# FFN hidden activations: fp16 high/low split moved into the quantiser, with 16-bit PE transposes into PSUM

A Trainium2 kernel in raw Bass, reviewed for correctness before it was run.

## The reference

~~~python
import numpy as np
import jax
import jax.numpy as jnp
def _softmax(x, axis=-1):
    return jax.nn.softmax(x, axis=axis)
def _gelu(x):
    return jax.nn.gelu(x, approximate=True)
def _silu(x):
    return jax.nn.silu(x)
def _sigmoid(x):
    return jax.nn.sigmoid(x)
def _layernorm(x, axis=-1, eps=1e-05):
    m = jnp.mean(x, axis=axis, keepdims=True)
    v = jnp.var(x, axis=axis, keepdims=True)
    return (x - m) / jnp.sqrt(v + eps)
def _scatter_add(tgt, idx, src, axis=0):
    return tgt.at[idx].add(src)
def _segment_sum(src, seg, n):
    return jax.ops.segment_sum(src, seg, n)
kernel_name = 'mk_early_fusion_d1_tok_img1024_r4_decdab'
def setup_inputs(seed: int=0):
    np.random.seed(seed)
    _w = jnp.asarray
    def _rec_inputs():
        import jax
        import jax.numpy as jnp
        _rk = jax.random.key(seed)
        x = 0.000106427 + 1.00001 * jax.random.normal(jax.random.fold_in(_rk, 1), (16, 3, 256, 256), jnp.float32)
        txt = 10 + 3.92921 * jax.random.normal(jax.random.fold_in(_rk, 2), (16, 512, 256), jnp.float32)
        return (x, txt)
    x, txt = _rec_inputs()
    def _L0_tok_setup():
        import jax, jax.numpy as jnp
        import numpy as np
        C = 3
        def _sobel_kernels():
            sx = jnp.array([[-1.0, 0.0, 1.0], [-2.0, 0.0, 2.0], [-1.0, 0.0, 1.0]], dtype=jnp.float32)
            sy = jnp.array([[1.0, 2.0, 1.0], [0.0, 0.0, 0.0], [-1.0, -2.0, -1.0]], dtype=jnp.float32)
            kx = jnp.broadcast_to(sx, (C, 1, 3, 3))
            ky = jnp.broadcast_to(sy, (C, 1, 3, 3))
            return (kx, ky)
        def _dwconv(x, k):
            return jax.lax.conv_general_dilated(x, k, window_strides=(1, 1), padding='SAME', dimension_numbers=('NCHW', 'OIHW', 'NCHW'), feature_group_count=C)
        key = jax.random.key(seed)
        x = jax.random.normal(key, (16, C, 256, 256), dtype=jnp.float32)
        return {'x': x}
    _L0_tok_all = _L0_tok_setup()
    _L0_tok_in = {k: v for k, v in _L0_tok_all.items() if k in ()}
    del _L0_tok_all
    def _L0_attn_setup():
        import jax, jax.numpy as jnp
        import numpy as np
        B, S, D = (2, 1024, 256)
        HEADS = 16
        HEAD_DIM = D // HEADS
        SCALE = HEAD_DIM ** 0.5
        key = jax.random.key(seed)
        kx, kq, kk, kv, ko = jax.random.split(key, 5)
        std = 1.0 / np.sqrt(D).astype(np.float32)
        x = jax.random.normal(kx, (B, S, D), dtype=jnp.float32)
        Wq = jax.random.normal(kq, (D, D), dtype=jnp.float32) * std
        Wk = jax.random.normal(kk, (D, D), dtype=jnp.float32) * std
        Wv = jax.random.normal(kv, (D, D), dtype=jnp.float32) * std
        Wo = jax.random.normal(ko, (D, D), dtype=jnp.float32) * std
        return {'x': x, 'Wq': Wq, 'Wk': Wk, 'Wv': Wv, 'Wo': Wo}
    _L0_attn_all = _L0_attn_setup()
    _L0_attn_in = {k: v for k, v in _L0_attn_all.items() if k in ('Wq', 'Wk', 'Wv', 'Wo')}
    del _L0_attn_all
    def _L0_ffn_setup():
        import jax, jax.numpy as jnp
        import numpy as np
        BLOCK = 16
        _GRID = jnp.array([0.0, 0.5, 1.0, 1.5, 2.0, 3.0, 4.0, 6.0], dtype=jnp.float32)
        _MID = jnp.array([0.25, 0.75, 1.25, 1.75, 2.5, 3.5, 5.0], dtype=jnp.float32)
        def fp4_quant_dequant(x):
            shape = x.shape
            xb = x.reshape(shape[:-1] + (shape[-1] // BLOCK, BLOCK))
            scale = jnp.max(jnp.abs(xb), axis=-1, keepdims=True) / 6.0
            scale = jnp.maximum(scale, jnp.float32(1e-12))
            xn = xb / scale
            idx = jnp.searchsorted(_MID, jnp.abs(xn))
            q = _GRID[idx] * jnp.sign(xn) * scale
            return q.reshape(shape)
        def fp4_linear(x, w):
            xq = fp4_quant_dequant(x)
            wq = fp4_quant_dequant(w)
            return jnp.einsum('bsk,nk->bsn', xq, wq)
        key = jax.random.key(seed)
        k1, k2, k3, k4 = jax.random.split(key, 4)
        H, I = (256, 704)
        x = jax.random.normal(k1, (4, 1024, H), dtype=jnp.float32)
        w_gate = jax.random.normal(k2, (I, H), dtype=jnp.float32) * 0.02
        w_up = jax.random.normal(k3, (I, H), dtype=jnp.float32) * 0.02
        w_down = jax.random.normal(k4, (H, I), dtype=jnp.float32) * 0.02
        return {'x': x, 'w_gate': w_gate, 'w_up': w_up, 'w_down': w_down}
    _L0_ffn_all = _L0_ffn_setup()
    _L0_ffn_in = {k: v for k, v in _L0_ffn_all.items() if k in ('w_gate', 'w_up', 'w_down')}
    del _L0_ffn_all
    return {'x': x, 'txt': txt, 'L0_attn_Wq': _L0_attn_in['Wq'], 'L0_attn_Wk': _L0_attn_in['Wk'], 'L0_attn_Wv': _L0_attn_in['Wv'], 'L0_attn_Wo': _L0_attn_in['Wo'], 'L0_ffn_w_gate': _L0_ffn_in['w_gate'], 'L0_ffn_w_up': _L0_ffn_in['w_up'], 'L0_ffn_w_down': _L0_ffn_in['w_down']}
def reference(x, txt, L0_attn_Wq, L0_attn_Wk, L0_attn_Wv, L0_attn_Wo, L0_ffn_w_gate, L0_ffn_w_up, L0_ffn_w_down):
    import jax
    import jax.numpy as jnp
    def _L0_tok_ref(x):
        import jax, jax.numpy as jnp
        import numpy as np
        C = 3
        def _sobel_kernels():
            sx = jnp.array([[-1.0, 0.0, 1.0], [-2.0, 0.0, 2.0], [-1.0, 0.0, 1.0]], dtype=jnp.float32)
            sy = jnp.array([[1.0, 2.0, 1.0], [0.0, 0.0, 0.0], [-1.0, -2.0, -1.0]], dtype=jnp.float32)
            kx = jnp.broadcast_to(sx, (C, 1, 3, 3))
            ky = jnp.broadcast_to(sy, (C, 1, 3, 3))
            return (kx, ky)
        def _dwconv(x, k):
            return jax.lax.conv_general_dilated(x, k, window_strides=(1, 1), padding='SAME', dimension_numbers=('NCHW', 'OIHW', 'NCHW'), feature_group_count=C)
        kx, ky = _sobel_kernels()
        Ix = _dwconv(x, kx)
        Iy = _dwconv(x, ky)
        G = jnp.hypot(Ix, Iy)
        return jnp.sum(G, axis=1)
    def _L0_attn_ref(x, Wq, Wk, Wv, Wo):
        import jax, jax.numpy as jnp
        import numpy as np
        B, S, D = (2, 1024, 256)
        HEADS = 16
        HEAD_DIM = D // HEADS
        SCALE = HEAD_DIM ** 0.5
        q = x @ Wq
        k = x @ Wk
        v = x @ Wv
        energy = jnp.einsum('bid,bjd->bij', q, k) * SCALE
        attn = jax.nn.softmax(energy, axis=-1)
        out = jnp.einsum('bij,bjd->bid', attn, v)
        return out @ Wo
    def _L0_ffn_ref(x, w_gate, w_up, w_down):
        import jax, jax.numpy as jnp
        import numpy as np
        BLOCK = 16
        _GRID = jnp.array([0.0, 0.5, 1.0, 1.5, 2.0, 3.0, 4.0, 6.0], dtype=jnp.float32)
        _MID = jnp.array([0.25, 0.75, 1.25, 1.75, 2.5, 3.5, 5.0], dtype=jnp.float32)
        def fp4_quant_dequant(x):
            shape = x.shape
            xb = x.reshape(shape[:-1] + (shape[-1] // BLOCK, BLOCK))
            scale = jnp.max(jnp.abs(xb), axis=-1, keepdims=True) / 6.0
            scale = jnp.maximum(scale, jnp.float32(1e-12))
            xn = xb / scale
            idx = jnp.searchsorted(_MID, jnp.abs(xn))
            q = _GRID[idx] * jnp.sign(xn) * scale
            return q.reshape(shape)
        def fp4_linear(x, w):
            xq = fp4_quant_dequant(x)
            wq = fp4_quant_dequant(w)
            return jnp.einsum('bsk,nk->bsn', xq, wq)
        gate = fp4_linear(x, w_gate)
        y = fp4_linear(x, w_up)
        h = jax.nn.silu(gate) * y
        return fp4_linear(h, w_down)
    h = _L0_tok_ref(x)
    h = jnp.concatenate([h, txt], axis=1)
    h = h + _L0_attn_ref(_layernorm(h, axis=-1), L0_attn_Wq, L0_attn_Wk, L0_attn_Wv, L0_attn_Wo)
    h = h + _L0_ffn_ref(_layernorm(h, axis=-1), L0_ffn_w_gate, L0_ffn_w_up, L0_ffn_w_down)
    return h
_drawn_inputs = setup_inputs
def setup_inputs(seed=0):
    import zlib
    import numpy as np
    out = dict(_drawn_inputs(seed))
    spreads = {}
    factors = {'L0_ffn_w_gate': 8.0, 'L0_ffn_w_up': 8.0, 'L0_ffn_w_down': 8.0}
    for name, (base, spread) in spreads.items():
        noise = np.random.default_rng([zlib.crc32(name.encode()), seed]).standard_normal(out[name].shape)
        drawn = base * np.exp(spread * noise) if base else spread * noise
        out[name] = jnp.asarray(drawn.astype(out[name].dtype))
    for name, factor in factors.items():
        out[name] = (out[name] * factor).astype(out[name].dtype)
    return out
~~~

## The kernel before

This version passed the check below.

Parts that the change does not touch are left out, as marked.

~~~python
from contextlib import ExitStack
import concourse.bass as bass
from concourse import mybir
F32 = mybir.dt.float32
F16 = mybir.dt.float16
BF16 = mybir.dt.bfloat16
U16 = mybir.dt.uint16
U32 = mybir.dt.uint32
ALU = mybir.AluOpType
ACT = mybir.ActivationFunctionType
AX = mybir.AxisListType
P = 128
TILES = 6
PAIRS = TILES // 2
D = 256
KT = D // P
S = TILES * P
IMG_TOKENS = 2 * P
CH = 3
ROWS = 4
PADW = D + 2
INNER = 704
HALF = INNER // 2
KC = 6
CHUNKS = [c * P for c in range(KC - 1)] + [INNER - P]
OVERLAP = KC * P - INNER
BLK = 16
PBLK = 2 * D // BLK
FBLK = INNER // BLK
WROWS = 88
WGRP = INNER // WROWS
EPS = 1e-5
SCALE = 4.0
GRID_MAX = 6.0
SCALE_MIN = 1e-12
TIE_DOWN = 1.0 + 2.0 ** -22
MAGIC = 96.0
EXP_HI = 0x7F80
EXP_BITS = 0x7F800000
TINY = 1e-30
SIZE_DOWN = 2.0 ** -12
PREP = [1, 2, 0]
def early_fusion_kernel(nc, x, txt, Wq, Wk, Wv, Wo, w_gate, w_up, w_down, out):
    B = x.shape[0]
    N = B * PAIRS
    with ExitStack() as ctx:
        def sb(name, shape, dt=F32):
            return ctx.enter_context(nc.sbuf_tensor(name, shape, dt))
        def ps(name, shape):
            return ctx.enter_context(nc.psum_tensor(name, shape, F32))
        def sem(name):
            return ctx.enter_context(nc.semaphore(name))
        ident = sb("ident", [P, P])
        ones = sb("ones", [P, P])
        neg_ident = sb("neg_ident", [P, P], F16)
        half_pow = sb("half_pow", [P, 2])
        img = sb("img", [P, CH, ROWS, D])
        vsum = sb("vsum", [P, CH, 2, D])
        smooth = sb("smooth", [P, CH, 2, PADW])
        vdiff = sb("vdiff", [P, CH, 2, PADW])
        hsum = sb("hsum", [P, CH, 2, D])
        grad = sb("grad", [P, 2, CH, 2, D])
# ... lines 63 to 68 left out
        xn = sb("xn", [P, 2, D])
        xnT = sb("xnT", [P, 2, 2, KT, S], F16)
        yT = sb("yT", [P, 2, 2, KT, S], F16)
        vo = sb("vo", [P, 2, 2, TILES, D], F16)
        negmax = sb("negmax", [P, 2])
        rowsum = sb("rowsum", [P, 2])
        rinv = sb("rinv", [P, 2])
        prob = sb("prob", [P, 2, S])
        probT = sb("probT", [P, 2, 2, S], F16)
        h1 = sb("h1", [P, 2, TILES, D])
        stats2 = sb("stats2", [P, 2, 6])
# ... lines 80 to 83 left out
        pair_v = sb("pair_v", [P, 2 * D])
        pair_r = sb("pair_r", [P, 3, 2 * D], BF16)
        pair_s = sb("pair_s", [P, 4, PBLK])
        xqT = sb("xqT", [P, PAIRS, 2, 2, KT, P], F16)
        gated = sb("gated", [P, 2, INNER])
        ffn_v = sb("ffn_v", [P, 2, INNER])
        ffn_r = sb("ffn_r", [P, 3, INNER], BF16)
        ffn_s = sb("ffn_s", [P, 2, 5, FBLK])
        row_s = sb("row_s", [P, 2, 2])
        down_s = sb("down_s", [P, 2])
        hqT = sb("hqT", [P, 2, KC, P], F16)
        res = sb("res", [P, PAIRS, 2, D])
        qk = sb("qk", [P, 2, KT, D], F16)
        vw = sb("vw", [P, 2, KT, D], F16)
        gT = sb("gT", [P, 2, KT, INNER], F16)
        uT = sb("uT", [P, 2, KT, INNER], F16)
        dT = sb("dT", [P, 2, KC, D], F16)
        w_size = sb("w_size", [P, 5, 2])
        neg_qk = sb("neg_qk", [P, 1])
# ... lines 103 to 110 left out
        wscale = sb("wscale", [P, 4, WGRP * D // BLK])
        energy = ps("energy", [P, 2, 512])
        gu = ps("gu", [P, 2, 512])
        turn = ps("turn", [P, 2, 512])
        rows = ps("rows", [P, 2, 512])
        energy_flat = energy[:, :, :].rearrange("p a b -> p (a b)")[:, 0:S]
        turn_flat = turn[:, :, :].rearrange("p a b -> p (a b)")[:, 0:S]
        attn_w_loaded = sem("attn_w_loaded")
        ffn_w_loaded = sem("ffn_w_loaded")
        img_loaded = sem("img_loaded")
        text_loaded = [sem("text_loaded_a"), sem("text_loaded_b")]
        out_stored = [sem(f"out_stored_{q}") for q in range(PAIRS)]
        consts_ready = sem("consts_ready")
        zeros_ready = sem("zeros_ready")
        w_turned = sem("w_turned")
# ... lines 126 to 180 left out
        gated_ready = sem("gated_ready")
        ffn_scaled = sem("ffn_scaled")
        ffn_arg = sem("ffn_arg")
        ffn_rounded = sem("ffn_rounded")
        ffn_quantised = sem("ffn_quantised")
        hq_turned = sem("hq_turned")
        hq_hi = sem("hq_hi")
        hq_rest = sem("hq_rest")
        hq_lo = sem("hq_lo")
        down_ready = sem("down_ready")
        down_taken = sem("down_taken")
        pool_step = sem("pool_step")
        vec_step = sem("vec_step")
        def there(J, off, n=N):
            return not isinstance(J, int) or 0 <= J + off < n
        def has_batch(b):
            return not isinstance(b, int) or 0 <= b < B
        FIRST = -5
        LOOP0 = PAIRS * 2
        TURNS = (N - 4 - LOOP0) // (PAIRS * 2)
        LOOP1 = LOOP0 + TURNS * PAIRS * 2
        END = N + 5
        WEIGHT_STEPS = {-5: ("attention", 0), -3: ("scale", 0), -2: ("turn", 0), -1: ("scale", 1), 0: ("turn", 1),
                        1: ("scale", 2), 2: ("turn", 2)}
        ROUND_IN = {-2: 0, 0: 1, 2: 2}
        def run(eng, slot, weight, around=None):
            for J in range(FIRST, LOOP0):
                slot(J, J // PAIRS, J % PAIRS, J // PAIRS % 2)
# ... lines 209 to 222 left out
        WEIGHTS = ((WROWS, WGRP * D), (WROWS, WGRP * D), (P, KT * INNER))
        TURN_A = 3
        block = ctx.enter_context(nc.Block())
        @block.sync
        def _(sp):
# ... lines 228 to 244 left out
            def slot(J, b, j, par):
                part = (j + 1) % PAIRS
                if part < 2 and there(J, 4):
# ... lines 248 to 252 left out
                    sp.dma_start(h[:, (par + dp) % 2, 2 + 2 * part:4 + 2 * part, :],
                                 txt[bt].rearrange("(p r) d -> p r d", p=P)[:, 2 * part:2 * part + 2, :])\
                        .then_inc(text_loaded[part], 16)
                if j == 0 and has_batch(b + 2):
                    sp.wait_ge(vdiff_ready, b + 2)
# ... lines 258 to 267 left out
            def weight(what, n):
                if what == "attention":
                    sp.wait_ge(w_product, 2)
                    load_ffn_weight(0)
                elif what == "turn" and n < 2:
                    load_ffn_weight(n + 1)
            run(sp, slot, weight)
            for q in range(PAIRS):
                sp.wait_ge(out_stored[q], 16 * B)
        @block.gpsimd
        def _(pool):
            nc.gpsimd.memset(ident[:], 0.0).then_inc(pool_step, 1)
            pool.wait_ge(pool_step, 1)
            nc.gpsimd.affine_select(out=ident[:], in_=ident[:], compare_op=ALU.not_equal, fill=1.0, base=0,
                                    pattern=[[-1, P]], channel_multiplier=1).then_inc(pool_step, 1)
            nc.gpsimd.memset(half_pow[:], -0.5)
            nc.gpsimd.memset(ones[:], 1.0)
            pool.wait_ge(pool_step, 2)
            nc.gpsimd.tensor_scalar(neg_ident[:], ident[:], -1.0, 0.0, ALU.mult, ALU.add).then_inc(consts_ready, 1)
            def times_blocks(o, a, s):
                n = s.shape[-1]
                return nc.gpsimd.tensor_tensor(o.rearrange("p (n k) -> p n k", k=BLK),
                                               a.rearrange("p (n k) -> p n k", k=BLK),
                                               s.unsqueeze(2).broadcast_to([o.shape[0], n, BLK]), ALU.mult)
            def weight(what, n):
                parts, cols = WEIGHTS[n]
                w, s = wbuf[0:parts, 0:cols], wscale[0:parts, :, 0:cols // BLK]
                if what == "scale":
                    pool.wait_ge(w_scaled, n + 1)
                    times_blocks(w, w, s[:, 3]).then_inc(w_arg, 1)
                if what == "round":
                    pool.wait_ge(w_rounded, n + 1)
                    times_blocks(w, wr[0:parts, 0, 0:cols], s[:, 1]).then_inc(w_quantised, 1)
            def ffn_arg_of(f, t):
                pool.wait_ge(ffn_scaled, 2 * f + t + 1)
                times_blocks(ffn_v[:, t], gated[:, t], ffn_s[:, t, 3]).then_inc(ffn_arg, 1)
            def ffn_value_of(f, t):
                pool.wait_ge(ffn_rounded, 2 * f + t + 1)
                times_blocks(ffn_v[:, t], ffn_r[:, 2], ffn_s[:, t, 4]).then_inc(ffn_quantised, 1)
            def slot(J, b, j, par):
                if there(J, -4):
                    ffn_arg_of(J - 4, 1)
                if j == 1 and has_batch(b + 1):
                    pool.wait_ge(rooted, b + 1 + 1)
                    nc.gpsimd.tensor_tensor(grad[:, 0, 0], grad[:, 0, 0], grad[:, 0, 1], ALU.add)\
                        .then_inc(channel_sum, 1)
                    pool.wait_ge(channel_sum, 2 * (b + 1) + 1)
                    nc.gpsimd.tensor_tensor(grad[:, 0, 0], grad[:, 0, 0], grad[:, 0, 2], ALU.add)\
                        .then_inc(channel_sum, 1)
                if there(J, -4):
                    ffn_value_of(J - 4, 1)
                if there(J, -1):
                    pool.wait_ge(ln2_var, J - 1 + 1)
                    nc.gpsimd.tensor_tensor(rstd2[:], var2[:, 3], half_pow[:], ALU.pow).then_inc(ln2_rstd, 1)
                if there(J, -1):
                    pool.wait_ge(pair_scaled, J - 1 + 1)
                    times_blocks(pair_v[:], pair_x[:], pair_s[:, 3]).then_inc(pair_arg, 1)
                if there(J, 4):
                    pool.wait_ge(ln1_var, J + 4 + 1)
                    nc.gpsimd.tensor_tensor(rstd[:], var[:, 3], half_pow[:], ALU.pow).then_inc(ln1_rstd, 1)
                if isinstance(J, int) and J in ROUND_IN:
                    weight("round", ROUND_IN[J])
# ... lines 330 to 342 left out
                if there(J, -1):
                    pool.wait_ge(pair_rounded, J - 1 + 1)
                    times_blocks(pair_v[:], pair_r[:, 2], pair_s[:, 1]).then_inc(pair_quantised, 1)
                if there(J, -3):
                    ffn_arg_of(J - 3, 0)
                if j == 0 and has_batch(b + 1):
                    pool.wait_ge(squared, 2 * (b + 1) + 2)
                    nc.gpsimd.tensor_tensor(grad[:, 0], grad[:, 0], grad[:, 1], ALU.add).then_inc(square_sum, 1)
                if j == 1 and has_batch(b + 2):
                    nc.gpsimd.tensor_tensor(vdiff[:, :, :, 1:D + 1], img[:, :, 2:4, :], img[:, :, 0:2, :],
                                            ALU.subtract).then_inc(vdiff_ready, 1)
                if j == 2 and has_batch(b + 2):
                    bs = b + 2
# ... lines 356 to 358 left out
                    nc.gpsimd.tensor_tensor(grad[:, 0], smooth[:, :, :, 2:PADW], smooth[:, :, :, 0:D],
                                            ALU.subtract).then_inc(grad_x, 1)
                if there(J, -3):
                    ffn_value_of(J - 3, 0)
            run(pool, slot, weight)
        @block.scalar
        def _(act):
            def weight(what, n):
                if what == "attention":
                    for n in range(TURN_A):
                        act.wait_ge(w_turned, n + 1)
                        nc.scalar.copy(wT[:, n].rearrange("p k n -> p (k n)"), turn[:, n % 2, :]).then_inc(w_hi, 1)
                    for n in range(2):
                        act.wait_ge(w_product, n + 1)
# ... lines 373 to 375 left out
                if what == "turn":
                    for k in range(KT):
                        act.wait_ge(w_turned, TURN_A + n * KT + k + 1)
                        if n < 2:
                            nc.scalar.copy((gT, uT)[n][:, 0, k].rearrange("p (a b) -> p a b", a=2),
                                           turn[:, :, 0:HALF]).then_inc(w_hi, 1)
                        else:
                            nc.scalar.copy(dT[:, 0, :, k * P:(k + 1) * P],
                                           turn_flat.rearrange("p (c n) -> p c n", c=KC)).then_inc(w_hi, 1)
            def turned_copy(dst, src, ready, n, done):
                act.wait_ge(ready, n)
                nc.scalar.copy(dst, src).then_inc(done, 1)
            def slot(J, b, j, par):
# ... lines 389 to 397 left out
                    nc.scalar.activation(gated[:, t, a * HALF:(a + 1) * HALF], gu[:, 0, 0:HALF], ACT.Silu,
                                         scale=w_size[:, 2, 0:1]).then_inc(silu_ready, 1)
                def square(g):
                    act.wait_ge(grad_scale, b + 1 + 1)
                    nc.scalar.activation(grad[:, g], grad[:, g], ACT.Square, scale=grad_size[:, 3:4])\
                        .then_inc(squared, 1)
                hq = [hqT[:, part].rearrange("p k t -> p (k t)") for part in range(2)]
                prep, dp = PREP[j], 1 - par
                tok = slice(prep * 2 * P, (prep + 1) * 2 * P)
                if there(J, -4):
                    turned_copy(hq[0], turn_flat, hq_turned, 2 * (J - 4) + 1, hq_hi)
                if there(J, 0):
                    exp(0)
                if there(J, -4):
                    turned_copy(hq[1], turn_flat, hq_rest, 2 * (J - 4) + 1, hq_lo)
                if there(J, -2):
                    turned_copy(xqT[:, (j - 2) % PAIRS, 0].rearrange("p a k t -> p (a k t)"), turn[:, 0, :],
                                xq_turned, J - 2 + 1, xq_hi)
                if there(J, 3):
                    turned_copy(xnT[:, dp, 0, :, tok], turn[:, 1, :].rearrange("p (k t) -> p k t", k=KT),
                                xn_turned, J + 3 + 1, xn_hi)
                if j == 0 and has_batch(b + 1):
                    for g, made in enumerate((grad_x, grad_y)):
                        act.wait_ge(made, b + 1 + 1)
                        if g:
                            act.wait_ge(grad_abs, 2 * (b + 1) + 1)
                        nc.scalar.activation(smooth[:, :, :, 1:D + 1], grad[:, g], ACT.Abs, scale=SIZE_DOWN,
                                             accum_out=grad_size[:, g:g + 1]).then_inc(grad_abs, 1)
                if there(J, 0):
                    exp(1)
                if there(J, -4):
                    turned_copy(hq[0], turn_flat, hq_turned, 2 * (J - 4) + 2, hq_hi)
                if there(J, -3):
                    silu(0, 0)
                if there(J, -4):
                    turned_copy(hq[1], turn_flat, hq_rest, 2 * (J - 4) + 2, hq_lo)
                if there(J, 3):
                    turned_copy(yT[:, dp, 0, :, tok], rows[:, 1, :].rearrange("p (k t) -> p k t", k=KT),
                                y_ready, J + 3 + 1, y_hi)
                    turned_copy(vo[:, dp, 0, 2 * prep:2 * prep + 2].rearrange("p a n -> p (a n)"), rows[:, 0, :],
                                vo_ready, J + 3 + 1, vo_hi)
                if there(J, 0):
                    turned_copy(probT[:, 0, 0], turn_flat, prob_turned, 2 * J + 1, prob_hi)
                if there(J, -3):
                    silu(0, 1)
                if there(J, 0):
                    turned_copy(probT[:, 0, 1], turn_flat, prob_rest, 2 * J + 1, prob_lo)
                if j == 0 and has_batch(b + 1):
                    square(0)
                if there(J, 0):
                    turned_copy(probT[:, 1, 0], turn_flat, prob_turned, 2 * J + 2, prob_hi)
                if j == 0 and has_batch(b + 1):
                    square(1)
# ... lines 451 to 461 left out
        def _(pe):
# ... lines 463 to 468 left out
            def flip(src, dst, first):
                return nc.tensor.matmul(dst, src, ident[0:src.shape[0], 0:src.shape[0]], start=first, stop=True,
                                        is_transpose=True, skip_group_check=True)
            def flip_row(src, starts):
                for c, s in enumerate(starts):
                    last = flip(src[:, s:s + P], turn_flat[:, c * P:(c + 1) * P], c % 4 == 0)
                return last
            def take_hi(hi):
                for lo_, hi_ in ((0, 512), (512, S)):
                    last = nc.tensor.matmul(turn_flat[:, lo_:hi_], neg_ident[:], hi[:, lo_:hi_], start=False,
                                            stop=True, skip_group_check=True)
                return last
            def spread(n, parts):
                pe.wait_ge(w_diag, n + 1)
                mm(turn[:, 0, 0:parts], ones[0:parts, :], diag[0:parts, 0:parts], True, True).then_inc(w_spread, 1)
            def turn_free(J):
                if J >= 0:
                    pe.wait_ge(prob_lo, 2 * J + 2)
                else:
                    pe.wait_ge(xn_lo, J + 3 + 1)
            def weight(what, n):
                if what == "attention":
                    pe.wait_ge(consts_ready, 1)
                    pe.wait_ge(attn_w_loaded, 64)
                    for n in range(TURN_A):
                        if n > 1:
                            pe.wait_ge(w_hi, n - 1)
                        for m in range(KT):
                            for k in range(KT):
                                last = flip(w_in[:, n, k, m * P:(m + 1) * P],
                                            turn[:, n % 2, (m * KT + k) * P:(m * KT + k + 1) * P], m + k == 0)
                        last.then_inc(w_turned, 1)
                    pe.wait_ge(w_hi, TURN_A)
                    for n, (lhs, rhs) in enumerate(((wT[:, 0], wT[:, 1]), (wT[:, 2], w_in[:, 3]))):
                        for k in range(KT):
                            for m in range(KT):
# ... lines 505 to 531 left out
            def slot(J, b, j, par):
                def energies(t):
# ... lines 534 to 536 left out
                    else:
                        pe.wait_ge(y_lo, J - j + PAIRS)
                        if not isinstance(J, int) or J > 0:
                            pe.wait_ge(max_ready, 2 * J)
                    for bank, (lo_, hi_) in enumerate(((0, 512), (512, S))):
                        for k in range(KT):
                            last = mm3(energy[:, bank, 0:hi_ - lo_],
                                       [yT[:, par, q, k, tile * P:(tile + 1) * P] for q in range(2)],
                                       [xnT[:, par, q, k, lo_:hi_] for q in range(2)], k == 0, k == KT - 1)
                    last.then_inc(energy_ready, 1)
                def turn_prob(t):
                    pe.wait_ge(exp_ready, 2 * J + t + 1)
                    if t:
                        pe.wait_ge(prob_lo, 2 * J + 1)
                    elif there(J, -4):
                        pe.wait_ge(hq_lo, 2 * (J - 4) + 2)
                    flip_row(prob[:, t], range(0, S, P)).then_inc(prob_turned, 1)
                def rest_prob(t):
                    pe.wait_ge(prob_hi, 2 * J + t + 1)
                    take_hi(probT[:, t, 0]).then_inc(prob_rest, 1)
                def attend(a, ap, t, bank):
                    pe.wait_ge(prob_lo, 2 * a + t + 1)
# ... lines 559 to 562 left out
                def gate_up(t, a):
# ... lines 564 to 566 left out
                    if not isinstance(f, int) or f > 0 or t + a > 0:
                        pe.wait_ge(gated_ready, 4 * f + 2 * t + a)
                    for n, w in enumerate((gT, uT)):
                        for k in range(KT):
                            last = mm3(gu[:, n, 0:HALF], [xqT[:, (j - 3) % PAIRS, q, t, k, :] for q in range(2)],
                                       [w[:, q, k, a * HALF:(a + 1) * HALF] for q in range(2)],
                                       k == 0, k == KT - 1)
                    last.then_inc(gate_up_ready, 1)
                def turn_hq(f, t):
                    pe.wait_ge(ffn_quantised, 2 * f + t + 1)
                    flip_row(ffn_v[:, t], CHUNKS).then_inc(hq_turned, 1)
                def rest_hq(f, t):
                    pe.wait_ge(hq_hi, 2 * f + t + 1)
                    take_hi(hqT[:, 0].rearrange("p k t -> p (k t)")).then_inc(hq_rest, 1)
                def down(f, t, bank):
                    pe.wait_ge(hq_lo, 2 * f + t + 1)
                    for c in range(KC):
                        last = mm3(rows[:, bank, 0:D], [hqT[:, q, c, :] for q in range(2)],
                                   [dT[:, q, c, :] for q in range(2)], c == 0, c == KC - 1)
                    last.then_inc(down_ready, 1)
                prep, dp = PREP[j], 1 - par
                if there(J, 0):
                    energies(0)
                if there(J, -4):
                    if there(J, -1):
                        pe.wait_ge(prob_lo, 2 * (J - 1) + 2)
                    else:
                        pe.wait_ge(hq_lo, 2 * (J - 5) + 2)
                    turn_hq(J - 4, 0)
                if there(J, -1):
                    if there(J, -5):
                        pe.wait_ge(down_taken, 2 * (J - 5) + 2)
                    else:
                        pe.wait_ge(y_lo, J - 1 + 4)
                    attend(J - 1, par if j else 1 - par, 1, 1)
                if there(J, -4):
                    rest_hq(J - 4, 0)
                if there(J, 0):
                    energies(1)
                if there(J, -2) or there(J, 3):
                    if there(J, -4):
                        pe.wait_ge(hq_lo, 2 * (J - 4) + 1)
                    elif there(J, -1):
                        pe.wait_ge(prob_lo, 2 * (J - 1) + 2)
                if isinstance(J, int) and J in ROUND_IN:
                    pe.wait_ge(w_scaled, ROUND_IN[J] + 1)
                if there(J, -2):
                    pe.wait_ge(pair_quantised, J - 2 + 1)
                    for a in range(2):
                        for k in range(KT):
                            i = a * KT + k
                            last = flip(pair_v[:, i * P:(i + 1) * P], turn[:, 0, i * P:(i + 1) * P], i == 0)
                    last.then_inc(xq_turned, 1)
                if there(J, 3):
# ... lines 621 to 623 left out
                    for k in range(KT):
                        for a in range(2):
                            i = k * 2 + a
                            last = flip(xn[:, a, k * P:(k + 1) * P], turn[:, 1, i * P:(i + 1) * P], i == 0)
                    last.then_inc(xn_turned, 1)
                if there(J, -3) and not there(J, 0):
# ... lines 630 to 637 left out
                        pe.wait_ge(xn_lo, J + 3 + 1)
                    if there(J, -2):
                        pe.wait_ge(xq_lo, J - 2 + 1)
                    turn_hq(J - 4, 1)
                if there(J, -3) and there(J, 0):
                    gate_up(0, 0)
                if there(J, -4):
                    rest_hq(J - 4, 1)
                if there(J, 3):
                    pe.wait_ge(xn_lo, J + 3 + 1)
                    if there(J, -1):
                        pe.wait_ge(attn_taken, 2 * (J - 1) + 2)
                    elif there(J, 2):
                        pe.wait_ge(y_lo, J + 3)
# ... lines 652 to 707 left out
        def _(dve):
# ... lines 709 to 713 left out
            def step_now():
                return step[0] + step[1]
            def settle(mark=None):
                dve.wait_ge(vec_step, step_now() if mark is None else mark)
            def block_max(src, s):
                return tick(nc.vector.tensor_reduce(s, src.rearrange("p (n k) -> p n k", k=BLK), AX.X, ALU.max,
# ... lines 720 to 742 left out
            def lo_part(dst, src, hi, ready, n, done):
                dve.wait_ge(ready, n)
                nc.vector.tensor_tensor(dst, src, hi, ALU.subtract).then_inc(done, 1)
            def size_of(n, parts):
                nc.vector.tensor_scalar(diag[0:parts, 0:parts], ident[0:parts, 0:parts], wmax[0:parts, 0:1], None,
                                        ALU.mult).then_inc(w_diag, 1)
                dve.wait_ge(w_spread, n + 1)
                tick(nc.vector.tensor_reduce(wmax[:, 1:2], turn[:, 0, 0:parts], AX.X, ALU.max))
                settle()
                tick(nc.vector.tensor_scalar(w_size[:, n, 0:1].bitcast(U32), wmax[:, 1:2].bitcast(U32), EXP_BITS,
                                             None, ALU.bitwise_and))
                settle()
                tick(nc.vector.tensor_scalar(w_size[:, n, 0:1], w_size[:, n, 0:1], TINY, None, ALU.max))
                settle()
                tick(nc.vector.reciprocal(w_size[:, n, 1:2], w_size[:, n, 0:1]))
            for edge in (img[:, :, 0, :], img[:, :, ROWS - 1, :], smooth[:, :, :, 0:1], smooth[:, :, :, D + 1:PADW],
                         vdiff[:, :, :, 0:1], vdiff[:, :, :, D + 1:PADW]):
                nc.vector.memset(edge, 0.0).then_inc(zeros_ready, 1)
            dve.wait_ge(zeros_ready, 6)
            dve.wait_ge(consts_ready, 1)
            def weight(what, n):
                if what == "attention":
                    for n, w in enumerate((qk, vw)):
                        dve.wait_ge(w_copied, n + 1)
                        tick(nc.vector.tensor_reduce(wmax[:, 0:1], wprod, AX.X, ALU.max, apply_absolute_value=True))
                        settle()
                        size_of(n, P)
                        settle()
                        hi = w[:, 0].rearrange("p k n -> p (k n)")
                        tick(nc.vector.tensor_scalar(hi, wprod, w_size[:, n, 1:2], None, ALU.mult))
                        settle()
                        nc.vector.scalar_tensor_tensor(w[:, 1].rearrange("p k n -> p (k n)"), wprod,
                                                       w_size[:, n, 1:2], hi, ALU.mult, ALU.subtract)\
                            .then_inc(w_lo, 1)
                    tick(nc.vector.tensor_scalar(neg_qk[:], w_size[:, 0, 0:1], -SCALE, None, ALU.mult))
                parts, cols = WEIGHTS[n]
                w, s, r = wbuf[0:parts, 0:cols], wscale[0:parts, :, 0:cols // BLK], wr[0:parts, :, 0:cols]
# ... lines 780 to 795 left out
                if what == "turn":
# ... lines 797 to 805 left out
                    if n == 2:
                        dve.wait_ge(w_lo, 2 + 3 * KT)
                        for part in range(2):
                            nc.vector.memset(dT[0:OVERLAP, part, KC - 1, :], 0.0).then_inc(zeros_ready, 1)
            def half_moments(st, v, mark):
                settle(mark)
# ... lines 812 to 823 left out
            def var_eps(v, mark, done):
                settle(mark)
                nc.vector.tensor_scalar(v[:, 3], v[:, 2], 1.0 / D, EPS, ALU.mult, ALU.add).then_inc(done, 1)
            def slot(J, b, j, par):
                att, prev, ffn, old = there(J, 0), there(J, -1), there(J, -3), there(J, -4)
# ... lines 829 to 834 left out
                def residual(a, t, bank):
# ... lines 836 to 838 left out
                    nc.vector.scalar_tensor_tensor(h1[:, ab, 2 * q + t, :], rows[:, bank, 0:D], rinv[:, t:t + 1],
                                                   h[:, ab, 2 * q + t, :], ALU.mult, ALU.add).then_inc(attn_taken, 1)
                def gate(f, t, a):
                    dve.wait_ge(silu_ready, 4 * f + 2 * t + a + 1)
# ... lines 843 to 845 left out
                def hidden_max(f, t):
                    dve.wait_ge(gated_ready, 4 * f + 2 * t + 2)
                    return block_max(gated[:, t], ffn_s[:, t, 0])
                def hidden_scales(f, t, mark):
                    s = ffn_s[:, t]
                    down = block_scales(s, mark)
                    plain = step_now()
                    settle(down)
                    nc.vector.reciprocal(s[:, 3], s[:, 2]).then_inc(ffn_scaled, 1)
                    settle(plain)
                    largest = tick(nc.vector.tensor_reduce(row_s[:, t, 0:1], s[:, 1], AX.X, ALU.max))
                    settle(largest)
                    inverse = tick(nc.vector.reciprocal(row_s[:, t, 1:2], row_s[:, t, 0:1]))
                    tick(nc.vector.tensor_tensor(down_s[:, t:t + 1], row_s[:, t, 0:1], w_size[:, 4, 0:1], ALU.mult))
                    settle(inverse)
                    tick(nc.vector.tensor_scalar(s[:, 4], s[:, 1], row_s[:, t, 1:2], None, ALU.mult))
                def finish(f, t, bank):
                    q = (j - 4) % PAIRS
                    bf, fp = batch_of(b, j, -4)
                    dve.wait_ge(down_ready, 2 * f + t + 1)
                    if t == 0 and there(J, -7):
                        dve.wait_ge(out_stored[q], 16 * bf)
                    nc.vector.scalar_tensor_tensor(res[:, q, t, :], rows[:, bank, 0:D], down_s[:, t:t + 1],
                                                   h1[:, (par + fp) % 2, 2 * q + t, :], ALU.mult, ALU.add)\
                        .then_inc(down_taken, 1)
                pq, pp = (j - 1) % PAIRS, par if j else 1 - par
# ... lines 872 to 877 left out
                def normalise(t):
                    ins = nc.vector.tensor_scalar(xn[:, t, :], h[:, lpar, 2 * lq + t, :], mean[:, t:t + 1],
                                                  rstd[:, t:t + 1], ALU.subtract, ALU.mult)
                    if t:
                        ins.then_inc(xn_ready, 1)
# ... lines 883 to 885 left out
                    gate(J - 4, 1, 1)
                    hidden_scales(J - 4, 1, hidden_max(J - 4, 1))
                if att:
                    row_max(0)
                if old:
                    dve.wait_ge(ffn_arg, 2 * (J - 4) + 2)
                    dve.wait_ge(ffn_quantised, 2 * (J - 4) + 1)
                    mark = upper_half(ffn_v[:, 1], ffn_r)
                    mark = exponent(ffn_r, mark)
                    mark = rounding_constant(ffn_r, mark)
                if prev:
                    residual(J - 1, 1, 1)
                if old:
                    mark = add_constant(ffn_r, mark)
                if prev:
                    dve.wait_ge(attn_taken, 2 * (J - 1) + 2)
                    for t in range(2):
                        moments = tick(nc.vector.bn_stats(stats2[:, t, :], h1[:, pp, 2 * pq + t, :]))
                if old:
                    grid_value(ffn_r, mark).then_inc(ffn_rounded, 1)
                if att:
                    row_max(1)
# ... lines 908 to 1001 left out
                if j == 1 and has_batch(b + 2):
                    dve.wait_ge(vsum_ready, b + 2 + 1)
                    nc.vector.scalar_tensor_tensor(smooth[:, :, :, 1:D + 1], img[:, :, 1:3, :], 2.0, vsum[:],
                                                   ALU.mult, ALU.add).then_inc(smooth_ready, 1)
                if j == 2 and has_batch(b + 2):
                    bs = b + 2
# ... lines 1008 to 1010 left out
                    nc.vector.scalar_tensor_tensor(grad[:, 1], vdiff[:, :, :, 1:D + 1], 2.0, hsum[:],
                                                   ALU.mult, ALU.add).then_inc(grad_y, 1)
                if ffn:
                    gate(J - 3, 1, 0)
                    dve.wait_ge(ffn_arg, 2 * (J - 3) + 1)
                    if old:
                        dve.wait_ge(ffn_quantised, 2 * (J - 4) + 2)
                    mark = upper_half(ffn_v[:, 0], ffn_r)
                    mark = exponent(ffn_r, mark)
                if old:
                    finish(J - 4, 1, 1)
                if ffn:
                    mark = rounding_constant(ffn_r, mark)
                    mark = add_constant(ffn_r, mark)
                    grid_value(ffn_r, mark).then_inc(ffn_rounded, 1)
                if att:
                    residual(J, 0, 0)
            STEPS_TURN = 304
            def around(turn_no):
                if turn_no is None:
                    print("steps in a turn", step[1])
                    assert step[1] == STEPS_TURN or STEPS_TURN == 0
                    step[0] = step[2] + TURNS * STEPS_TURN
                else:
                    step[2] = step[0] + step[1]
                    step[0] = step[2] + turn_no * STEPS_TURN
                step[1] = 0
            run(dve, slot, weight, around)
_INS = ['x', 'txt', 'L0_attn_Wq', 'L0_attn_Wk', 'L0_attn_Wv', 'L0_attn_Wo', 'L0_ffn_w_gate', 'L0_ffn_w_up',
        'L0_ffn_w_down']
_OUTS = [((16, 768, 256), 'float32')]
def kernel(**inputs):
# ... lines 1043 to 1048 left out
    for name in _INS:
        a = _np.ascontiguousarray(inputs[name])
        arrays[f"in_{name}_dram"] = a
        args.append(nc.dram_tensor(f"in_{name}_dram", a.shape, _mybir.dt.from_np(a.dtype), kind="ExternalInput").ap())
    for i, (shape, dtype) in enumerate(_OUTS):
        dt = _mybir.dt.from_np(_np.dtype(dtype))
        args.append(nc.dram_tensor(f"out_{i}_dram", shape, dt, kind="ExternalOutput").ap())
# ... lines 1056 to 1059 left out
~~~

## The change

The quantised hidden row used to be transposed in fp32 and then split into fp16 high and low parts by a copy, a negative-identity matmul and a second copy. Now the block scale is split once into a bf16 high part and an fp32 remainder. GpSimd multiplies the grid value by each and writes two fp16 rows in place over `ffn_v`. The PE transposes both rows in fp16 into the two `turn` banks, and one ScalarE copy moves both to `hqT`, which removes a PE/ScalarE round trip per tile.

~~~diff
--- before.py
+++ after.py
@@ -52,8 +52,9 @@
             return ctx.enter_context(nc.semaphore(name))
         ident = sb("ident", [P, P])
         ones = sb("ones", [P, P])
         neg_ident = sb("neg_ident", [P, P], F16)
+        ident16 = sb("ident16", [P, P], F16)
         half_pow = sb("half_pow", [P, 2])
         img = sb("img", [P, CH, ROWS, D])
         vsum = sb("vsum", [P, CH, 2, D])
         smooth = sb("smooth", [P, CH, 2, PADW])
@@ -86,10 +87,12 @@
         pair_s = sb("pair_s", [P, 4, PBLK])
         xqT = sb("xqT", [P, PAIRS, 2, 2, KT, P], F16)
         gated = sb("gated", [P, 2, INNER])
         ffn_v = sb("ffn_v", [P, 2, INNER])
+        hq = ffn_v[:, :, :].bitcast(F16).rearrange("p t (q n) -> p t q n", q=2)
         ffn_r = sb("ffn_r", [P, 3, INNER], BF16)
         ffn_s = sb("ffn_s", [P, 2, 5, FBLK])
+        ffn_s_hi = sb("ffn_s_hi", [P, 2, FBLK], BF16)
         row_s = sb("row_s", [P, 2, 2])
         down_s = sb("down_s", [P, 2])
         hqT = sb("hqT", [P, 2, KC, P], F16)
         res = sb("res", [P, PAIRS, 2, D])
@@ -113,8 +116,9 @@
         gu = ps("gu", [P, 2, 512])
         turn = ps("turn", [P, 2, 512])
         rows = ps("rows", [P, 2, 512])
         energy_flat = energy[:, :, :].rearrange("p a b -> p (a b)")[:, 0:S]
+        turn16 = turn[:, :, :].bitcast(F16)[:, :, 0:KC * P]
         turn_flat = turn[:, :, :].rearrange("p a b -> p (a b)")[:, 0:S]
         attn_w_loaded = sem("attn_w_loaded")
         ffn_w_loaded = sem("ffn_w_loaded")
         img_loaded = sem("img_loaded")
@@ -183,11 +187,9 @@
         ffn_arg = sem("ffn_arg")
         ffn_rounded = sem("ffn_rounded")
         ffn_quantised = sem("ffn_quantised")
         hq_turned = sem("hq_turned")
-        hq_hi = sem("hq_hi")
-        hq_rest = sem("hq_rest")
-        hq_lo = sem("hq_lo")
+        hq_taken = sem("hq_taken")
         down_ready = sem("down_ready")
         down_taken = sem("down_taken")
         pool_step = sem("pool_step")
         vec_step = sem("vec_step")
@@ -283,8 +285,9 @@
             nc.gpsimd.memset(half_pow[:], -0.5)
             nc.gpsimd.memset(ones[:], 1.0)
             pool.wait_ge(pool_step, 2)
             nc.gpsimd.tensor_scalar(neg_ident[:], ident[:], -1.0, 0.0, ALU.mult, ALU.add).then_inc(consts_ready, 1)
+            nc.gpsimd.tensor_scalar(ident16[:], ident[:], 1.0, 0.0, ALU.mult, ALU.add).then_inc(consts_ready, 1)
             def times_blocks(o, a, s):
                 n = s.shape[-1]
                 return nc.gpsimd.tensor_tensor(o.rearrange("p (n k) -> p n k", k=BLK),
                                                a.rearrange("p (n k) -> p n k", k=BLK),
@@ -302,9 +305,10 @@
                 pool.wait_ge(ffn_scaled, 2 * f + t + 1)
                 times_blocks(ffn_v[:, t], gated[:, t], ffn_s[:, t, 3]).then_inc(ffn_arg, 1)
             def ffn_value_of(f, t):
                 pool.wait_ge(ffn_rounded, 2 * f + t + 1)
-                times_blocks(ffn_v[:, t], ffn_r[:, 2], ffn_s[:, t, 4]).then_inc(ffn_quantised, 1)
+                times_blocks(hq[:, t, 0], ffn_r[:, 2], ffn_s_hi[:, t]).then_inc(ffn_quantised, 1)
+                times_blocks(hq[:, t, 1], ffn_r[:, 2], ffn_s[:, t, 4]).then_inc(ffn_quantised, 1)
             def slot(J, b, j, par):
                 if there(J, -4):
                     ffn_arg_of(J - 4, 1)
                 if j == 1 and has_batch(b + 1):
@@ -400,17 +404,15 @@
                 def square(g):
                     act.wait_ge(grad_scale, b + 1 + 1)
                     nc.scalar.activation(grad[:, g], grad[:, g], ACT.Square, scale=grad_size[:, 3:4])\
                         .then_inc(squared, 1)
-                hq = [hqT[:, part].rearrange("p k t -> p (k t)") for part in range(2)]
+                hq_out = hqT[:, :].rearrange("p q k t -> p q (k t)")
                 prep, dp = PREP[j], 1 - par
                 tok = slice(prep * 2 * P, (prep + 1) * 2 * P)
                 if there(J, -4):
-                    turned_copy(hq[0], turn_flat, hq_turned, 2 * (J - 4) + 1, hq_hi)
+                    turned_copy(hq_out, turn16, hq_turned, 2 * (J - 4) + 1, hq_taken)
                 if there(J, 0):
                     exp(0)
-                if there(J, -4):
-                    turned_copy(hq[1], turn_flat, hq_rest, 2 * (J - 4) + 1, hq_lo)
                 if there(J, -2):
                     turned_copy(xqT[:, (j - 2) % PAIRS, 0].rearrange("p a k t -> p (a k t)"), turn[:, 0, :],
                                 xq_turned, J - 2 + 1, xq_hi)
                 if there(J, 3):
@@ -425,13 +427,11 @@
                                              accum_out=grad_size[:, g:g + 1]).then_inc(grad_abs, 1)
                 if there(J, 0):
                     exp(1)
                 if there(J, -4):
-                    turned_copy(hq[0], turn_flat, hq_turned, 2 * (J - 4) + 2, hq_hi)
+                    turned_copy(hq_out, turn16, hq_turned, 2 * (J - 4) + 2, hq_taken)
                 if there(J, -3):
                     silu(0, 0)
-                if there(J, -4):
-                    turned_copy(hq[1], turn_flat, hq_rest, 2 * (J - 4) + 2, hq_lo)
                 if there(J, 3):
                     turned_copy(yT[:, dp, 0, :, tok], rows[:, 1, :].rearrange("p (k t) -> p k t", k=KT),
                                 y_ready, J + 3 + 1, y_hi)
                     turned_copy(vo[:, dp, 0, 2 * prep:2 * prep + 2].rearrange("p a n -> p (a n)"), rows[:, 0, :],
@@ -487,9 +487,9 @@
                 else:
                     pe.wait_ge(xn_lo, J + 3 + 1)
             def weight(what, n):
                 if what == "attention":
-                    pe.wait_ge(consts_ready, 1)
+                    pe.wait_ge(consts_ready, 2)
                     pe.wait_ge(attn_w_loaded, 64)
                     for n in range(TURN_A):
                         if n > 1:
                             pe.wait_ge(w_hi, n - 1)
@@ -548,9 +548,9 @@
                     pe.wait_ge(exp_ready, 2 * J + t + 1)
                     if t:
                         pe.wait_ge(prob_lo, 2 * J + 1)
                     elif there(J, -4):
-                        pe.wait_ge(hq_lo, 2 * (J - 4) + 2)
+                        pe.wait_ge(hq_taken, 2 * (J - 4) + 2)
                     flip_row(prob[:, t], range(0, S, P)).then_inc(prob_turned, 1)
                 def rest_prob(t):
                     pe.wait_ge(prob_hi, 2 * J + t + 1)
                     take_hi(probT[:, t, 0]).then_inc(prob_rest, 1)
@@ -572,15 +572,17 @@
                                        [w[:, q, k, a * HALF:(a + 1) * HALF] for q in range(2)],
                                        k == 0, k == KT - 1)
                     last.then_inc(gate_up_ready, 1)
                 def turn_hq(f, t):
-                    pe.wait_ge(ffn_quantised, 2 * f + t + 1)
-                    flip_row(ffn_v[:, t], CHUNKS).then_inc(hq_turned, 1)
-                def rest_hq(f, t):
-                    pe.wait_ge(hq_hi, 2 * f + t + 1)
-                    take_hi(hqT[:, 0].rearrange("p k t -> p (k t)")).then_inc(hq_rest, 1)
+                    pe.wait_ge(ffn_quantised, 4 * f + 2 * t + 2)
+                    for q in range(2):
+                        for c, at in enumerate(CHUNKS):
+                            last = nc.tensor.matmul(turn16[:, q, c * P:(c + 1) * P], hq[:, t, q, at:at + P],
+                                                    ident16[:], start=c == 0, stop=True, is_transpose=True,
+                                                    skip_group_check=True)
+                    last.then_inc(hq_turned, 1)
                 def down(f, t, bank):
-                    pe.wait_ge(hq_lo, 2 * f + t + 1)
+                    pe.wait_ge(hq_taken, 2 * f + t + 1)
                     for c in range(KC):
                         last = mm3(rows[:, bank, 0:D], [hqT[:, q, c, :] for q in range(2)],
                                    [dT[:, q, c, :] for q in range(2)], c == 0, c == KC - 1)
                     last.then_inc(down_ready, 1)
@@ -590,23 +592,21 @@
                 if there(J, -4):
                     if there(J, -1):
                         pe.wait_ge(prob_lo, 2 * (J - 1) + 2)
                     else:
-                        pe.wait_ge(hq_lo, 2 * (J - 5) + 2)
+                        pe.wait_ge(hq_taken, 2 * (J - 5) + 2)
                     turn_hq(J - 4, 0)
                 if there(J, -1):
                     if there(J, -5):
                         pe.wait_ge(down_taken, 2 * (J - 5) + 2)
                     else:
                         pe.wait_ge(y_lo, J - 1 + 4)
                     attend(J - 1, par if j else 1 - par, 1, 1)
-                if there(J, -4):
-                    rest_hq(J - 4, 0)
                 if there(J, 0):
                     energies(1)
                 if there(J, -2) or there(J, 3):
                     if there(J, -4):
-                        pe.wait_ge(hq_lo, 2 * (J - 4) + 1)
+                        pe.wait_ge(hq_taken, 2 * (J - 4) + 1)
                     elif there(J, -1):
                         pe.wait_ge(prob_lo, 2 * (J - 1) + 2)
                 if isinstance(J, int) and J in ROUND_IN:
                     pe.wait_ge(w_scaled, ROUND_IN[J] + 1)
@@ -640,10 +640,8 @@
                         pe.wait_ge(xq_lo, J - 2 + 1)
                     turn_hq(J - 4, 1)
                 if there(J, -3) and there(J, 0):
                     gate_up(0, 0)
-                if there(J, -4):
-                    rest_hq(J - 4, 1)
                 if there(J, 3):
                     pe.wait_ge(xn_lo, J + 3 + 1)
                     if there(J, -1):
                         pe.wait_ge(attn_taken, 2 * (J - 1) + 2)
@@ -758,9 +756,9 @@
             for edge in (img[:, :, 0, :], img[:, :, ROWS - 1, :], smooth[:, :, :, 0:1], smooth[:, :, :, D + 1:PADW],
                          vdiff[:, :, :, 0:1], vdiff[:, :, :, D + 1:PADW]):
                 nc.vector.memset(edge, 0.0).then_inc(zeros_ready, 1)
             dve.wait_ge(zeros_ready, 6)
-            dve.wait_ge(consts_ready, 1)
+            dve.wait_ge(consts_ready, 2)
             def weight(what, n):
                 if what == "attention":
                     for n, w in enumerate((qk, vw)):
                         dve.wait_ge(w_copied, n + 1)
@@ -857,9 +855,12 @@
                     settle(largest)
                     inverse = tick(nc.vector.reciprocal(row_s[:, t, 1:2], row_s[:, t, 0:1]))
                     tick(nc.vector.tensor_tensor(down_s[:, t:t + 1], row_s[:, t, 0:1], w_size[:, 4, 0:1], ALU.mult))
                     settle(inverse)
-                    tick(nc.vector.tensor_scalar(s[:, 4], s[:, 1], row_s[:, t, 1:2], None, ALU.mult))
+                    high = tick(nc.vector.tensor_scalar(ffn_s_hi[:, t], s[:, 1], row_s[:, t, 1:2], None, ALU.mult))
+                    settle(high)
+                    tick(nc.vector.scalar_tensor_tensor(s[:, 4], s[:, 1], row_s[:, t, 1:2], ffn_s_hi[:, t],
+                                                        ALU.mult, ALU.subtract))
                 def finish(f, t, bank):
                     q = (j - 4) % PAIRS
                     bf, fp = batch_of(b, j, -4)
                     dve.wait_ge(down_ready, 2 * f + t + 1)
@@ -888,9 +889,9 @@
                 if att:
                     row_max(0)
                 if old:
                     dve.wait_ge(ffn_arg, 2 * (J - 4) + 2)
-                    dve.wait_ge(ffn_quantised, 2 * (J - 4) + 1)
+                    dve.wait_ge(ffn_quantised, 4 * (J - 4) + 2)
                     mark = upper_half(ffn_v[:, 1], ffn_r)
                     mark = exponent(ffn_r, mark)
                     mark = rounding_constant(ffn_r, mark)
                 if prev:
@@ -1013,9 +1014,9 @@
                 if ffn:
                     gate(J - 3, 1, 0)
                     dve.wait_ge(ffn_arg, 2 * (J - 3) + 1)
                     if old:
-                        dve.wait_ge(ffn_quantised, 2 * (J - 4) + 2)
+                        dve.wait_ge(ffn_quantised, 4 * (J - 4) + 4)
                     mark = upper_half(ffn_v[:, 0], ffn_r)
                     mark = exponent(ffn_r, mark)
                 if old:
                     finish(J - 4, 1, 1)
@@ -1024,9 +1025,9 @@
                     mark = add_constant(ffn_r, mark)
                     grid_value(ffn_r, mark).then_inc(ffn_rounded, 1)
                 if att:
                     residual(J, 0, 0)
-            STEPS_TURN = 304
+            STEPS_TURN = 316
             def around(turn_no):
                 if turn_no is None:
                     print("steps in a turn", step[1])
                     assert step[1] == STEPS_TURN or STEPS_TURN == 0
~~~

## The check

The check is the build for the chip, then a run in the instruction-level simulator with its race detector on. The run must end, and the outputs must be finite and agree with the reference within bounds. The ways it can end:

A. it passes
B. a data race: two accesses to the same memory (SBUF, PSUM or DRAM) that nothing orders, a PSUM bank conflict among them
C. a semaphore race: a wait that different increments can meet, or an increment or clear that is not ordered with a wait and can change what the wait sees
D. deadlock or hang: instructions wait on each other for ever, whether the build finds the cycle, the simulator stops, or the run times out
E. NaN or inf turns up in an output or on the way
F. wrong values: finite, but they differ from the reference by more than the check allows
G. a read of memory that was never written or still holds another tile's data, or an access out of bounds
H. the build refuses the kernel: no space, an operand or instruction that the hardware rules do not allow, or a check of the builder such as low-precision accumulation
I. the chip stops the program with an error

## The review, before the run

**`ffn_v` / `hq` reuse.** The view `"p t (q n) -> p t q n"` puts two rows of 704 fp16 (1408 B each) exactly over one row of 704 fp32 (2816 B). GpSimd overwrites the argument only after `ffn_rounded`, when DVE has already consumed it through `upper_half`. The next `ffn_arg_of` for the same `t` must follow the PE transpose. ScalarE waits on `hq_turned` for both `t` in slot J before `silu(0, 0)`, then `silu_ready`, `gate`, `ffn_scaled` and GpSimd follow. That chain does not use the removed semaphores.

**`ffn_quantised` counts.** There are two increments per (f, t), all from GpSimd, in the order (f,0), (f,1), (f+1,0). After (f,t) the count is 4f+2t+2, which is the PE wait. DVE waits for 4(J-4)+2 before reusing `ffn_r` for t=1, and 4(J-4)+4 before reusing it for t=0. All three match, and no producer moved, so no new cycle appears.

**`ffn_s_hi`.** It is written with a tick, followed by `settle(high)` before the remainder reads it. GpSimd reads it after `ffn_rounded`. The settles between `upper_half` and `grid_value` cover the later ticks and therefore this one. Rewriting row 0 comes after the 4(J-4)+2 wait. Rewriting row 1 comes after the previous slot's +4 wait.

**`STEPS_TURN`.** One more tick per `hidden_scales`, two calls per slot, six slots per turn gives 12; 304 + 12 = 316.

**`turn` banks.** High goes to bank 0 and low to bank 1, 768 fp16 = 1536 B in each 2 KiB bank.
- Before: t=0 waits for `prob_lo` 2(J-1)+2, or for `hq_taken` 2(J-5)+2 in the tail. t=1 waits for `xn_lo` and `xq_lo`.
- After: `xq`/`xn` wait for `hq_taken` 2(J-4)+1, and `turn_prob(0)` waits for 2(J-4)+2.
- In the last slots, with neither `xq` nor `xn`, t=1 is protected by `down(f, 0)`, which waits on `hq_taken`. Its call is not shown. It must precede `turn_hq(f, 1)`, because the old code already overwrote `hqT[:, 0]` on `hq_turned` alone.

**`hqT`.** Both halves are now written where only the high half was. The same argument orders `down` before the next overwrite.

**Lost transitive order.** `hq_lo` used to imply `exp(0)` or `silu(0, 0)` was done; `hq_taken` does not.
- For slots 0 to 3 there was no hidden transpose, so the `energy` ordering cannot have relied on it.
- `gu` is guarded by `gated_ready`, which follows `silu_ready`.

**PSUM written-bits.** Each bank's first transpose has `start=c == 0`; the other five write disjoint columns. The PSUM page of the Trainium skill says 2-byte transposes overwrite rather than accumulate and land correctly for unit step, even length and word-aligned runs. Here runs are 128 elements at 256 B steps. Later fp32 groups in these banks open with their own `start`, so `take_hi` for `prob` is unaffected.

**Dtypes and shapes.** The transpose has fp16 input, fp16 `ident16` and fp16 output. `hq_out` and `turn16` are both [128, 2, 768]. 704/16 = 44 = `FBLK`. The last chunk starts at 576 and its 64 repeated rows meet the zeroed part of `dT`.

**Constants.** `consts_ready` reaches 2 in GpSimd order, and PE and DVE both wait for 2.

**Numerics.** A bf16 scale (8 bits) times a grid value (2 bits) fits fp16's 11 bits. The remainder is about 2^-9 of the scale and is rounded to fp16, leaving roughly 2^-20. Values stay near 6 or below, so nothing overflows. fp16 subnormal steps cost about 3e-8 relative to the row's largest scale.

**Space.** 256 + 176 B more per partition; three semaphores become one.

The least trusted places are the fp16 view of an fp32 PSUM tensor as a transpose target, SBUF headroom, and any use of a removed semaphore in code not shown. None shows a concrete fault.

A 88%, B 4%, C 1%, D 1%, E 1%, F 2%, G 1%, H 2%, I 0%

Forecast: A.

## The result

The version passed the check.

## Why

The version passed the build and the simulated run. The printed lines account for most of the places where this change could have gone wrong.

**Counts on `ffn_quantised`.** Each tile now gives two increments, both from GpSimd in program order. Slot J runs `ffn_value_of(J - 4, 1)` and later `ffn_value_of(J - 3, 0)`, so the count after (f, t) is 4f+2t+2.
- The PE waits for `4 * f + 2 * t + 2`, which needs both fp16 rows.
- DVE waits for `4 * (J - 4) + 2` before refilling `ffn_r` for t=1, and for `4 * (J - 4) + 4` before refilling it for t=0.
- Keeping the old `2 * f + t + 1` would have let the PE transpose rows that GpSimd had not yet written.

**The overlay of `hq` on `ffn_v`.** Two rows of 704 fp16 values fill one row of 704 fp32 values. GpSimd multiplies from `ffn_r[:, 2]`, not from `ffn_v`, so neither product destroys the other's input. DVE has taken the fp32 argument with `upper_half` before it raises `ffn_rounded`. For t=0 the next overwrite is behind ScalarE's copy on `hq_turned`, then `silu(0, 0)`, `ffn_scaled` and `ffn_arg_of`.

**The `turn` banks.** `turn16` uses 1536 B of each 2 KiB bank, and both banks were already shared with the other transposes.
- The t=0 transpose waits for `prob_lo` at `2 * (J - 1) + 2`. That step itself came after `turn_prob(0)` of the slot before, which in that slot waits for `hq_taken` at `2 * (J - 5) + 2`, so the previous t=1 copy is covered. In the tail, without `there(J, -1)`, the transpose waits for that count itself.
- The `xq` and `xn` transposes wait for `hq_taken` at `2 * (J - 4) + 1`, and t=1 waits behind their `xq_lo` and `xn_lo`.
- `turn_prob(0)` waits for `2 * (J - 4) + 2`.

**Written bits.** `start=c == 0` is set on the first chunk in each bank, and the later chunks write other columns. The PSUM page of the Trainium skill says that a 2-byte transpose overwrites and never accumulates, and that bf16 and fp8 transposes were seen not to set the bits of their outputs. The change therefore had to drop `take_hi` for these rows, and it does. Keeping that `start=False` product on 16-bit data would have had no sound sum to add to.

**Step count.** One extra tick in `hidden_scales`, twice a slot over six slots, makes 304 + 12 = 316. With 304 left in place the `assert step[1] == STEPS_TURN or STEPS_TURN == 0` would have stopped the build.

**The split scale.** `settle(high)` stands between writing `ffn_s_hi` and subtracting it. An 8-bit scale times a 2-bit grid value fits fp16's 11 bits, so the high row is exact in the normal range. While it too is in fp16's normal range, the low row holds the rest to about 2^-19 to 2^-20 of the product; below that its error is half a subnormal step.

**Constants.** `ident16` adds a second increment to `consts_ready`, and both waits became 2.

**Not settled.** In slots N+2 and N+3 neither `xq` nor `xn` is transposed. What orders t=1 behind the copy of t=0 there is in lines left out; `down(f, 0)`, which waits on `hq_taken`, is the likely guard. The same call must come before the copy that overwrites `hqT`. The pass shows that the race detector reported nothing there, but not which line holds it. The margins of the numerical bounds and of SBUF space are not shown either.

## On a chip

A chip run was not run. The PSUM page of the Trainium skill reports trn2 measurements in which 2-byte transposes land at their own addresses for unit-step, even-length, word-aligned runs, and the 128-element runs of `turn16` have that form. Nothing shown tests this kernel's timing or its bank ordering on silicon.

## The review in hindsight

The forecast was right. The deciding step was to recount `ffn_quantised` in GpSimd program order, giving 4f+2t+2 after (f, t), and to match that with the PE wait and both DVE waits. The second was to follow `turn` through its other users in a slot, including the last slots where `xq` and `xn` are absent.

Two statements are firmer than the printed lines allow. "Rewriting row 0 comes after the 4(J-4)+2 wait" depends on where `hidden_scales(J - 3, 0)` is called, and that call is left out. "The settles between `upper_half` and `grid_value` cover the later ticks" depends on function bodies that are also left out. Both are plausible, and the old `s[:, 4]` needed the same order, which would have been the better argument. The review did mark `down(f, 0)` as not shown and argued from the old overwrite of `hqT[:, 0]`, which is sound.

Of its least trusted places, the pass closes all three for the build and the simulator: the build accepted the fp16 PSUM view, space sufficed, and no leftover use of `hq_hi`, `hq_rest` or `hq_lo` stopped it.

## What to carry to other kernels

When one producer instruction becomes two on the same semaphore, recompute every wait on it from the producer's program order, including the waits that only guard reuse of a buffer. When several semaphores collapse into one, list what each old wait implied about other buffers and find a remaining wait for each, the last slots of the loop included. When an fp32 PE transpose becomes a 2-byte one, check that no later matmul without `start` expects to add onto its output. Recount any hand-kept step total in the same edit.
